# A change to a kernel

A Trainium2 kernel in Tile for eight cores. Each change is traced through the code before it is run; then its result is given, and at the end why.

## The inputs

From the reference program:

~~~python
kernel_name = 'mk_recurrent_d1_jaxref_r8_ba447c'
~~~

The reference program's inputs, by name, type and shape, before any split over the cores:

~~~text
L0_attn_x: bfloat16 [4, 1024, 128]
L0_attn_w_qkv: bfloat16 [128, 384]
L0_attn_b_qkv: bfloat16 [384]
L0_attn_w_out: bfloat16 [128, 128]
L0_attn_b_out: bfloat16 [128]
L0_ffn_gate_w: bfloat16 [16, 128]
L0_ffn_gate_bias: bfloat16 [16]
L0_ffn_Wg: bfloat16 [16, 64, 128]
L0_ffn_Wu: bfloat16 [16, 64, 128]
L0_ffn_Wd: bfloat16 [16, 128, 64]
L0_ffn_Ws_g: bfloat16 [128, 128]
L0_ffn_Ws_u: bfloat16 [128, 128]
L0_ffn_Ws_d: bfloat16 [128, 128]
~~~

## The kernel

This version passes the check below.

~~~python
from concourse import mybir, bass
BF = mybir.dt.bfloat16
F = mybir.dt.float32
I32 = mybir.dt.int32
AF = mybir.ActivationFunctionType
OP = mybir.AluOpType
AX = mybir.AxisListType
E = mybir.EngineType
NEG = -1.0e30
SCALE = 8 ** -0.5
BOUND = 60.0
def input_shard_spec():
    return {"L0_attn_x": (("core_a", "core_b"), None, None)}
def kernel(tc, ins, outs):
    nc = tc.nc
    with (
        tc.sbuf_pool(name="sb", bufs=1) as sb,
        tc.sbuf_pool(name="wk", bufs=3) as wk,
        tc.psum_pool(name="ps", bufs=1) as ps,
    ):
        with tc.manual_schedule():
            build(tc, nc, ins, outs[0], sb, wk, ps)
def build(tc, nc, ins, out, sb, wk, ps):
    V, S, G, T = nc.vector, nc.scalar, nc.gpsimd, nc.tensor
    def U(name, dt=F):
        return ps.tile([128, 2, 512 if dt is F else 1024], dt, name=name, tag="u", bufs=2)
    def P1(name, shape=(128, 512), dt=F):
        return ps.tile(list(shape), dt, name=name, tag="s", bufs=3)
    def mm(o, l, r, st, sp=True):
        return T.matmul(o, lhsT=l, rhs=r, start=st, stop=sp, skip_group_check=True)
    x = ins["L0_attn_x"]
    xs = sb.tile([128, 8, 128], BF, name="xs")
    xv = x[0].rearrange("(s p) d -> p s d", p=128)
    nc.sync.dma_start(out=xs[:, 0:2, :], in_=xv[:, 0:2, :])
    nc.scalar.dma_start(out=xs[:, 2:5, :], in_=xv[:, 2:5, :])
    nc.sync.dma_start(out=xs[:, 5:8, :], in_=xv[:, 5:8, :])
    S.preload_act_table_set("natural_log_exp_and_others")
    wqkv = sb.tile([128, 384], BF, name="wqkv")
    nc.scalar.dma_start(out=wqkv[:], in_=ins["L0_attn_w_qkv"][:, :])
    brow = sb.tile([1, 384], BF, name="brow")
    nc.sync.dma_start(out=brow[:], in_=ins["L0_attn_b_qkv"].rearrange("(o n) -> o n", o=1))
    gw = sb.tile([16, 128], BF, name="gw")
    nc.scalar.dma_start(out=gw[:], in_=ins["L0_ffn_gate_w"][:, :])
    wd = sb.tile([128, 16, 64], BF, name="wd")
    nc.sync.dma_start(out=wd[:], in_=ins["L0_ffn_Wd"].rearrange("e h i -> h e i"))
    wuN = sb.tile([128, 1, 1024], BF, name="wuN")
    nc.sync.dma_start_transpose(out=wuN[:], in_=ins["L0_ffn_Wu"].rearrange("e i h -> (e i) h"))
    wsT = [sb.tile([128, 1, 128], BF, name=f"wsT{i}") for i in range(3)]
    for i, k in ((1, "L0_ffn_Ws_u"), (0, "L0_ffn_Ws_g"), (2, "L0_ffn_Ws_d")):
        nc.sync.dma_start_transpose(out=wsT[i][:], in_=ins[k][:, :])
    wgN = sb.tile([128, 1, 1024], BF, name="wgN")
    nc.sync.dma_start_transpose(out=wgN[:], in_=ins["L0_ffn_Wg"].rearrange("e i h -> (e i) h"))
    gb = sb.tile([128, 16], BF, name="gb")
    nc.sync.dma_start(out=gb[:], in_=ins["L0_ffn_gate_bias"].rearrange("(o n) -> o n", o=1).to_broadcast([128, 16]))
    wo = sb.tile([128, 128], BF, name="wo")
    nc.sync.dma_start(out=wo[0:96, :], in_=ins["L0_attn_w_out"][32:128, :])
    nc.sync.dma_start(out=wo[96:128, :], in_=ins["L0_attn_w_out"][0:32, :])
    bo = sb.tile([1, 128], BF, name="bo")
    nc.sync.dma_start(out=bo[:], in_=ins["L0_attn_b_out"].rearrange("(o n) -> o n", o=1))
    par_sp = nc.sync.snap(nc.sync.partition_id() % 2)
    xo = sb.tile([128, 2, 256], BF, name="xo")
    for jp in range(2):
        for jj in range(2):
            nc.sync.dma_start(out=xo[64 * jj : 64 * jj + 64, jp, :].rearrange("t (e d) -> t e d", e=2),
                              in_=x[0, bass.ds(par_sp * 128 + 512 * jp + 256 * jj, 128)].rearrange("(t e) d -> t e d", e=2))
    fill = sb.tile([128, 512], BF, name="fill")
    V.memset(fill[:], 0.0)
    ones = sb.tile([1, 128], BF, name="ones")
    V.memset(ones[:], 1.0)
    qG = sb.tile([128, 4, 512], BF, name="qG")
    for a in range(4):
        V.memset(qG[:, a, :], 0.0)
    eps = sb.tile([128, 1], F, name="eps")
    V.memset(eps[:], 1e-5)
    par_v = nc.vector.snap(nc.vector.partition_id() % 2)
    vG = sb.tile([128, 8, 4, 9], BF, name="vG")
    V.memset(vG[:, :, :, 8:9], 1.0)
    vL = sb.tile([128, 8, 4, 25], BF, name="vL")
    V.memset(vL[:, :, :, 24:25], 1.0)
    gs8 = sb.tile([128, 4, 8], F, name="gs8")
    V.memset(gs8[:], NEG)
    idn = sb.tile([128, 128], BF, name="idn")
    G.memset(idn[:], 0.0)
    G.affine_select(out=idn[:], in_=idn[:], compare_op=OP.not_equal, fill=1.0, base=0, pattern=[[-1, 128]], channel_multiplier=1)
    xnT = sb.tile([128, 9 * 128], BF, name="xnT")
    G.memset(xnT[:, 0:128], 0.0)
    prow = sb.tile([1, 2, 4, 32], BF, name="prow")
    G.memset(prow[:], 0.0)
    c2 = sb.tile([1, 2], BF, name="c2")
    G.memset(c2[:, 0:1], NEG)
    G.memset(c2[:, 1:2], 0.0)
    for t, row in ((1, 27), (0, 9)):
        V.tensor_copy(prow[:, t, :, row : row + 1], c2[:, bass.ds(par_v, 1)].unsqueeze(1).to_broadcast([1, 4, 1]))
    wqk = sb.tile([128, 4, 4, 32], BF, name="wqk")
    G.memset(wqk[:], 0.0)
    bqk = sb.tile([1, 4, 4, 32], BF, name="bqk")
    G.memset(bqk[:], 0.0)
    G.memset(bqk[:, 0, :, 9:10], 1.0)
    G.memset(bqk[:, 1, :, 8:9], 1.0)
    G.memset(bqk[:, 2, :, 27:28], 1.0)
    G.memset(bqk[:, 3, :, 24:27], 1.0)
    wq, wk_, wv_ = wqkv[:, 0:128], wqkv[:, 128:256], wqkv[:, 256:384]
    bq, bk, bv = brow[:, 0:128], brow[:, 128:256], brow[:, 256:384]
    rm4 = sb.tile([128, 3, 4], F, name="rm4")
    G.memset(rm4[:], 1.0)
    G.affine_select(out=rm4[:], in_=rm4[:], compare_op=OP.is_ge, fill=0.0, base=0, pattern=[[-8, 3], [-32, 4]], channel_multiplier=1)
    G.affine_select(out=rm4[:], in_=rm4[:], compare_op=OP.is_ge, fill=0.0, base=7, pattern=[[8, 3], [32, 4]], channel_multiplier=-1)
    G.affine_select(out=rm4[:], in_=rm4[:], compare_op=OP.not_equal, fill=1.0, base=-24, pattern=[[-1, 3], [-32, 4]], channel_multiplier=1)
    G.affine_select(out=rm4[:], in_=rm4[:], compare_op=OP.not_equal, fill=1.0, base=-27, pattern=[[0, 3], [-32, 4]], channel_multiplier=1)
    rmask = sb.tile([128, 3], F, name="rmask")
    for i, src in ((1, wk_), (0, wq)):
        G.tensor_copy(wqk[:, 2 + i, :, 0:24], src[:, 32:128].rearrange("p (a d) -> p a d", a=4))
        G.tensor_copy(wqk[:, i, :, 0:8], src[:, 0:32].rearrange("p (a d) -> p a d", a=4))
    for i, src in ((0, bq), (1, bk)):
        G.tensor_copy(bqk[:, i, :, 0:8], src[:, 0:32].rearrange("p (a d) -> p a d", a=4))
        G.tensor_copy(bqk[:, 2 + i, :, 0:24], src[:, 32:128].rearrange("p (a d) -> p a d", a=4))
    w4 = wqk[:].rearrange("p t a c -> p t (a c)")
    b4 = bqk[:].rearrange("p t a c -> p t (a c)")
    pr = prow[:].rearrange("p t a c -> p t (a c)")
    maskL = sb.tile([128, 32], BF, name="maskL")
    G.memset(maskL[:], 3.0e38)
    for h in range(2):
        sl = maskL[64 * h : 64 * h + 64, :]
        G.affine_select(out=sl, in_=sl, compare_op=OP.is_ge, fill=0.0, base=0, pattern=[[-1, 32]], channel_multiplier=1)
        G.affine_select(out=sl, in_=sl, compare_op=OP.is_ge, fill=0.0, base=32, pattern=[[1, 32]], channel_multiplier=-1)
    hblk = sb.tile([128, 16], F, name="hblk")
    G.memset(hblk[:], 1.0)
    G.affine_select(out=hblk[:], in_=hblk[:], compare_op=OP.is_ge, fill=0.0, base=0, pattern=[[-8, 16]], channel_multiplier=1)
    G.affine_select(out=hblk[:], in_=hblk[:], compare_op=OP.is_ge, fill=0.0, base=7, pattern=[[8, 16]], channel_multiplier=-1)
    maskD = sb.tile([128, 128], BF, name="maskD")
    G.memset(maskD[:], 0.0)
    G.affine_select(out=maskD[:], in_=maskD[:], compare_op=OP.is_ge, fill=NEG, base=0, pattern=[[1, 128]], channel_multiplier=-1)
    r3 = sb.tile([96, 3], F, name="r3")
    G.memset(r3[:], 1.0)
    G.affine_select(out=r3[:], in_=r3[:], compare_op=OP.is_ge, fill=0.0, base=0, pattern=[[-32, 3]], channel_multiplier=1)
    G.affine_select(out=r3[:], in_=r3[:], compare_op=OP.is_ge, fill=0.0, base=31, pattern=[[32, 3]], channel_multiplier=-1)
    i3 = sb.tile([96, 32], BF, name="i3")
    G.tensor_tensor(i3[:], idn[0:96, 0:32], idn[0:96, 32:64], OP.add)
    G.tensor_tensor(i3[:], i3[:], idn[0:96, 64:96], OP.add)
    pg = ps.tile([128, 512], F, name="pg", tag="w", bufs=1)
    mm(pg[:], fill[:, 0:128], fill[:], True, False)
    def warm(n, cols=368):
        for i in range(n):
            mm(pg[:, 144 : 144 + cols], fill[:, 0:128], fill[:, 0:cols], False)
    warm(75, 70)
    bst = sb.tile([128, 8, 6], F, name="bst")
    mv = sb.tile([128, 8, 2], F, name="mv")
    lnv = sb.tile([128, 8], F, name="lnv")
    rstd = sb.tile([128, 8], F, name="rstd")
    nmr = sb.tile([128, 8], F, name="nmr")
    xn = sb.tile([128, 8, 128], BF, name="xn")
    tp = [P1(f"tp{h}", (128, 544), BF) for h in range(2)]
    wdT = sb.tile([128, 8, 128], BF, name="wdT")
    wdv = wd[:].rearrange("h e i -> h (e i)").rearrange("h (p r) -> h r p", r=8)
    wgv = wgN[:, 0, :].rearrange("d (p r) -> d r p", r=8)
    wuv = wuN[:, 0, :].rearrange("d (p r) -> d r p", r=8)
    def wgT(r):
        return wgv[:, r, :] if r < 8 else wsT[0][:, 0, :]
    def wuT(r):
        return wuv[:, r, :] if r < 8 else wsT[1][:, 0, :]
    def wdTr(r):
        return wdT[:, r, :] if r < 8 else wsT[2][:, 0, :]
    gwT = sb.tile([128, 16], BF, name="gwT")
    bcol = sb.tile([128, 8], F, name="bcol")
    bab = sb.tile([128, 2], F, name="bab")
    bvc = sb.tile([128, 1], BF, name="bvc")
    def rs(h):
        r = slice(4 * h, 4 * h + 4)
        S.activation(lnv[:, r], mv[:, r, 1], AF.Ln, bias=eps[:, 0:1])
        S.activation(rstd[:, r], lnv[:, r], AF.Exp, scale=-0.5)
    def nrm_s(lo, hi):
        V.scalar_tensor_tensor(nmr[:, lo:hi], mv[:, lo:hi, 0], -1.0, rstd[:, lo:hi], OP.mult, OP.mult)
        for s in range(lo, hi):
            S.activation(xn[:, s, :], xs[:, s, :], AF.Identity, bias=nmr[:, s : s + 1], scale=rstd[:, s : s + 1])
    def nrm_v(s):
        V.tensor_scalar(xn[:, s, :], xs[:, s, :], mv[:, s, 0:1], rstd[:, s : s + 1], OP.subtract, OP.mult)
    for s in range(4):
        V.bn_stats(bst[:, s, :], xs[:, s, :])
    for s in range(4):
        V.bn_aggr(mv[:, s, :], bst[:, s, :])
    rs(0)
    for s in range(4, 8):
        V.bn_stats(bst[:, s, :], xs[:, s, :])
    for s in range(4, 8):
        V.bn_aggr(mv[:, s, :], bst[:, s, :])
    nrm_s(0, 1)
    rs(1)
    for s in range(1, 4):
        nrm_v(s)
    nrm_s(6, 7)
    T.transpose(tp[1][:, 512:528], gw[:], idn[0:16, 0:16])
    for s in range(4):
        T.transpose(tp[0][:, 128 * s : 128 * s + 128], xn[:, s, :], idn[:])
    nrm_v(4)
    nrm_v(5)
    nrm_v(7)
    V.tensor_copy(xnT[:, bass.ds((1 - par_v) * 128, 512)], tp[0][:, 0:512])
    misc = P1("misc")
    for i, row in enumerate([b4[:, t, :] for t in range(4)] + [bq, bk]):
        mm(misc[:, i : i + 1], row, ones[:, 0:1], i == 0)
    mm(misc[0:96, 6:7], bv[:, 32:128], ones[:, 0:1], False)
    mm(misc[96:128, 6:7], bv[:, 0:32], ones[:, 0:1], False)
    wtp = ps.tile([128, 2, 1024], BF, name="wtp", tag="u", bufs=2)
    for r in range(8):
        T.transpose(wtp[:, 0, 128 * r : 128 * r + 128], wdv[:, r, :], idn[:])
    S.copy(wdT[:].rearrange("p r h -> p (r h)"), wtp[:, 0, :])
    for s in range(4, 8):
        T.transpose(tp[1][:, 128 * (s % 4) : 128 * (s % 4) + 128], xn[:, s, :], idn[:])
    warm(1)
    V.tensor_copy(xnT[:, bass.ds((1 - par_v) * 128 + 512, 512)], tp[1][:, 0:512])
    own = xnT[:, 128 : 128 + 1024].rearrange("p (j two t) -> p j two t", j=4, two=2)[:, :, 0, :]
    V.tensor_copy(bcol[:, 0:7], misc[:, 0:7])
    V.tensor_reduce(rmask[:], rm4[:], AX.X, OP.add)
    V.tensor_copy(gwT[:], tp[1][:, 512:528])
    qT = [sb.tile([128, 512], BF, name=f"qT{t}") for t in range(2)]
    kT = [sb.tile([128, 1024], BF, name=f"kT{t}") for t in range(2)]
    qL = sb.tile([128, 3, 512], BF, name="qL")
    bm = sb.tile([128, 4], F, name="bm")
    bmax = sb.tile([1, 1], F, name="bmax")
    flag = sb.tile([1, 1], I32, name="flag")
    lgv = misc[:, 64:128]
    def kproj(t):
        pk = U("pk")
        for hb in range(2):
            mm(pk[:, hb, :], w4[:, 2 * t + 1, :], xnT[:, 512 * hb : 512 * hb + 512], True, hb == 1)
        mm(pk[:, 0, 0:128], pr[:, t, :], ones[:], False)
        S.activation(kT[t][:], pk[:].rearrange("p b n -> p (b n)"), AF.Identity, bias=bcol[:, 2 * t + 1 : 2 * t + 2])
    def qproj(t):
        pq = P1("pq")
        mm(pq[:], w4[:, 2 * t, :], own, True)
        return pq
    e_ = sb.tile([128, 64], F, name="e_")
    na = sb.tile([128, 64], F, name="na")
    pc = [P1("pc0")]
    mm(pc[0][:], wk_, xnT[:, 0:512], True)
    pq1 = qproj(1)
    pc.append(U("pc1"))
    mm(pc[1][:, 0, :], wk_, xnT[:, 512:1024], True)
    S.activation(qT[1][:], pq1[:], AF.Identity, bias=bcol[:, 2:3])
    xnO = sb.tile([128, 512], BF, name="xnO")
    G.tensor_copy(xnO[:].rearrange("p (j t) -> p j t", j=4), own)
    for r in range(3):
        G.tensor_scalar(qL[:, r, :], qT[1][:], rmask[:, r : r + 1], 0.0, OP.mult, OP.add)
    V.tensor_reduce(bm[:, 0:1], pc[0][:], AX.X, OP.max, apply_absolute_value=True)
    V.tensor_reduce(bm[:, 3:4], pc[1][:, 0, :], AX.X, OP.max, apply_absolute_value=True)
    kproj(1)
    pcq = P1("pcq")
    mm(pcq[:], wq, own, True)
    for j in range(4):
        mm(lgv[:, 16 * j : 16 * j + 16], own[:, j, :], gwT[:], True)
    V.tensor_reduce(bm[:, 1:2], pcq[:], AX.X, OP.max, apply_absolute_value=True)
    V.scalar_tensor_tensor(bab[:], bcol[:, 4:6], -1.0, bcol[:, 4:6], OP.mult, OP.max)
    V.tensor_tensor(bm[:, 0:1], bm[:, 0:1], bm[:, 3:4], OP.max)
    V.tensor_tensor(bm[:, 0:1], bm[:, 0:1], bab[:, 1:2], OP.add)
    V.scalar_tensor_tensor(bm[:, 2:3], bm[:, 1:2], bab[:, 0:1], bm[:, 0:1], OP.add, OP.mult)
    kproj(0)
    mm(misc[0:1, 130:146], bm[:, 2:3], hblk[:], True)
    pq0 = qproj(0)
    V.tensor_copy(bvc[:], bcol[:, 6:7])
    V.tensor_reduce(bmax[:], misc[0:1, 130:146], AX.X, OP.max)
    V.tensor_scalar(flag[:], bmax[:], BOUND / SCALE, None, OP.is_lt)
    S.activation(qT[0][:], pq0[:], AF.Identity, bias=bcol[:, 0:1])
    for a in range(4):
        G.tensor_copy(qG[32 * a : 32 * a + 32, a, :], qT[0][32 * a : 32 * a + 32, :])
    S.activation(na[:], lgv, AF.Abs)
    S.activation(e_[:], na[:], AF.Exp, scale=-1.0)
    sc = sb.tile([128, 64], F, name="sc")
    rc = sb.tile([128, 64], F, name="rc")
    V.scalar_tensor_tensor(sc[:], lgv, 0.0, e_[:], OP.is_ge, OP.max)
    pw = U("pw")
    for g in (1, 0):
        for i in range(4):
            j, cp = (4 * g + i) // 2, i % 2
            for p2 in range(2):
                st = 128 * (2 * j + 1) + 64 * cp + 32 * p2 - 32
                mm(pw[64 * p2 : 64 * p2 + 64, g, 96 * i : 96 * i + 96], xnT[:, st : st + 64], wv_[:, 32:128], True)
    pv = P1("pv")
    for s in range(8):
        mm(pv[:, 32 * s : 32 * s + 32], xnT[:, 128 * s : 128 * s + 128], wv_[:, 0:32], True)
    for g in (1, 0):
        V.tensor_copy(vL[:, 4 * g : 4 * g + 4, :, 0:24].rearrange("p s a d -> p (s a) d"), pw[:, g, 0:384].rearrange("p (x d) -> p x d", d=24))
    S.copy(vG[:, :, :, 0:8].rearrange("p s h d -> p (s h) d"), pv[:, 0:256].rearrange("p (x d) -> p x d", d=8))
    warm(4)
    safe = nc.values_load(flag[0:1, 0:1], engines=(E.PE, E.DVE, E.Activation, E.Pool), min_val=0, max_val=1)
    with tc.If(safe == 0):
        true_max(tc, nc, sb, U, P1, mm, qT, kT, qL, qG, rmask, maskD, idn)
    sel16 = sb.tile([16, 128], BF, name="sel16")
    G.memset(sel16[:], 1.0)
    G.affine_select(out=sel16[:], in_=sel16[:], compare_op=OP.is_ge, fill=0.0, base=0, pattern=[[1, 128]], channel_multiplier=-8)
    G.affine_select(out=sel16[:], in_=sel16[:], compare_op=OP.is_ge, fill=0.0, base=7, pattern=[[-1, 128]], channel_multiplier=8)
    sf = sb.tile([128, 4, 4, 4], F, name="sf")
    hi = sb.tile([128, 16, 2], F, name="hi")
    s2 = sb.tile([128, 16, 2], F, name="s2")
    s1 = sb.tile([128, 4, 4], F, name="s1")
    m8 = sb.tile([128, 4, 8], F, name="m8")
    off = sb.tile([128, 4, 4], F, name="off")
    mk = sb.tile([128, 4, 16], F, name="mk")
    m9 = sb.tile([128, 4, 8], F, name="m9")
    sel = sb.tile([128, 4, 16], F, name="sel")
    ws = sb.tile([128, 4], F, name="ws")
    cw = sb.tile([128, 4, 16], BF, name="cw")
    cwT = sb.tile([16, 512], BF, name="cwT")
    cwb = sb.tile([128, 512], BF, name="cwb")
    up = sb.tile([128, 9, 512], BF, name="up")
    bo2 = sb.tile([1, 128], BF, name="bo2")
    sc4 = sc[:].rearrange("p (j e) -> p j e", j=4)
    sfx = sf[:].rearrange("p j g e -> p (j g) e")
    def route0():
        V.tensor_scalar(rc[:], e_[:], 1.0, None, OP.add)
        V.reciprocal(rc[:], rc[:])
    def route1():
        V.tensor_tensor(sc[:], sc[:], rc[:], OP.mult)
        V.tensor_tensor(sf[:].rearrange("p j g e -> p j (g e)"), sc4, gb[:].unsqueeze(1).to_broadcast([128, 4, 16]), OP.add)
    def route2():
        V.tensor_tensor(hi[:], sfx[:, :, 0:2], sfx[:, :, 2:4], OP.max)
        V.tensor_tensor(s2[:], sfx[:, :, 0:2], sfx[:, :, 2:4], OP.add)
        V.tensor_tensor(s1[:].rearrange("p j g -> p (j g)"), hi[:, :, 0], hi[:, :, 1], OP.add)
        V.tensor_tensor(s2[:, :, 0], s2[:, :, 0], s2[:, :, 1], OP.max)
    def route3():
        V.tensor_tensor(gs8[:, :, 0:4], s1[:], s2[:, :, 0].rearrange("p (j g) -> p j g", j=4), OP.max)
        for j in range(4):
            V.max(m8[:, j, :], gs8[:, j, :])
    def route4():
        V.tensor_tensor(off[:], gs8[:, :, 0:4], m8[:, :, 1:2].to_broadcast([128, 4, 4]), OP.is_lt)
    def route5():
        V.scalar_tensor_tensor(
            mk[:].rearrange("p j (g e) -> p (j g) e", g=4),
            off[:].rearrange("p j g -> p (j g)").unsqueeze(2).to_broadcast([128, 16, 4]),
            NEG, sfx, OP.mult, OP.add)
    def route6():
        for j in range(4):
            V.max(m9[:, j, :], mk[:, j, :])
    def route7():
        V.tensor_tensor(sel[:], mk[:], m9[:, :, 3:4].to_broadcast([128, 4, 16]), OP.is_ge)
    def route8():
        V.tensor_tensor(sel[:], sel[:], sc4, OP.mult)
    def route9():
        V.tensor_reduce(ws[:], sel[:], AX.X, OP.add)
    def route10():
        V.tensor_scalar(ws[:], ws[:], 1e-20, 0.4, OP.add, OP.mult)
    def route11():
        V.reciprocal(ws[:], ws[:])
    def route12():
        V.tensor_tensor(cw[:], sel[:], ws[:].unsqueeze(2).to_broadcast([128, 4, 16]), OP.mult)
    pcwb = [None, None]
    def cwt():
        pcwb[0] = P1("pcw", (128, 1024), BF)
        for j in range(4):
            T.transpose(pcwb[0][0:16, 128 * j : 128 * j + 128], cw[:, j, :], idn[:])
        V.tensor_copy(cwT[:], pcwb[0][0:16, 0:512])
    def cwbc():
        pcb = P1("pcb")
        mm(pcb[:], sel16[:], cwT[:], True)
        V.tensor_copy(cwb[:], pcb[:])
    def upm(r):
        pu = P1("pu")
        mm(pu[:], wuT(r), xnO[:], True)
        if r < 8:
            V.tensor_tensor(up[:, r, :], pu[:], cwb[:], OP.mult)
        else:
            V.tensor_copy(up[:, r, :], pu[:])
    def outbias():
        pbo = P1("pbo")
        mm(pbo[0:1, 0:128], bvc[:], wo[:], True)
        V.tensor_tensor(bo2[:], pbo[0:1, 0:128], bo[:], OP.add)
    ctxT = [sb.tile([128, 256], BF, name=f"ctxT{jp}") for jp in range(2)]
    acc = []
    po = []
    def l_scores(jp, ap):
        u = U("ul")
        for jj in range(2):
            for c in range(4):
                for b in range(2):
                    a = 2 * ap + b
                    q0 = 128 * (2 * jp + jj) + 32 * c
                    k0 = 128 * (2 * (2 * jp + jj) + 1) + 32 * (c - 1)
                    col = 192 * jj + 96 * (c // 2)
                    p0 = 64 * (c % 2)
                    mm(u[p0 : p0 + 64, b, col : col + 96], kT[1][32 * a : 32 * a + 32, k0 : k0 + 64],
                       qL[32 * a : 32 * a + 32, :, q0 : q0 + 32], True)
        return u, 384
    def l_mask(jp, ap, pt):
        v = pt[:, :, 0:384].rearrange("p b (x q) -> p b x q", q=32)
        V.tensor_tensor(v, v, maskL[:].unsqueeze(1).unsqueeze(1).to_broadcast([128, 2, 12, 32]), OP.min)
    def l_out(jp, ap, pt):
        if not acc:
            acc.extend(P1(f"acc{p2}") for p2 in range(2))
        for jj in range(2):
            for b in range(2):
                for c in range(4):
                    a = 2 * ap + b
                    p2, cp = c % 2, c // 2
                    col = 192 * jj + 96 * cp
                    o = 100 * (2 * jj + cp) + 25 * a
                    mm(acc[p2][0:96, o : o + 25], pt[64 * p2 : 64 * p2 + 64, b, col : col + 96],
                       vL[64 * p2 : 64 * p2 + 64, 2 * (2 * jp + jj) + cp, a, :], True)
    cL = [sb.tile([96, 2, 2, 2, 96], BF, name=f"cL{jp}") for jp in range(2)]
    rl = sb.tile([96, 2, 16], F, name="rl")
    rlm = sb.tile([96, 2, 16, 3], F, name="rlm")
    def l_norm(jp):
        av = [acc[p2][0:96, 0:400].rearrange("p (x n) -> p x n", n=25) for p2 in range(2)]
        for p2 in range(2):
            V.reciprocal(rl[:, p2, :], av[p2][:, :, 24])
        V.tensor_tensor(rlm[:].rearrange("p b x r -> p (b x) r"), rl[:].rearrange("p b x -> p (b x)").unsqueeze(2).to_broadcast([96, 32, 3]),
                        r3[:].unsqueeze(1).to_broadcast([96, 32, 3]), OP.mult)
        for p2 in range(2):
            V.tensor_tensor(cL[jp][:, :, :, p2, :].rearrange("p j c (a r d) -> p (j c) a r d", a=4, r=3),
                            acc[p2][0:96, 0:400].rearrange("p (x a n) -> p x a n", a=4, n=25)[:, :, :, 0:24].rearrange("p x a (r d) -> p x a r d", d=8),
                            rlm[:, p2, :, :].rearrange("p (x a) r -> p x a r", a=4).unsqueeze(4).to_broadcast([96, 4, 4, 3, 8]), OP.mult)
    def l_tr(jp):
        ptl = P1("ptl")
        for x in range(8):
            mm(ptl[0:96, 32 * x : 32 * x + 32], cL[jp][:, x // 4, (x // 2) % 2, x % 2, :], i3[:], True)
        V.tensor_copy(ctxT[jp][0:96, :], ptl[0:96, 0:256])
    def g_scores(hp, slots):
        u = U("ug")
        n = 0
        for s in slots:
            w = 512 - 128 * (s // 2)
            for b in range(2):
                mm(u[:, b, n : n + w], kT[0][:, 128 * s : 128 * s + 128], qG[:, 2 * hp + b, 512 - w : 512], True)
            n += w
        return u, n
    def g_mask(hp, slots, pt):
        n = 0
        for s in slots:
            if s % 2:
                v = pt[:, :, n : n + 128]
                G.affine_select(out=v, in_=v, compare_op=OP.is_ge, fill=0.0, base=0, pattern=[[0, 2], [1, 128]], channel_multiplier=-1)
            n += 512 - 128 * (s // 2)
    def g_out(hp, slots, pt):
        n = 0
        for s in slots:
            for b in range(2):
                a = 2 * hp + b
                for j in range(s // 2, 4):
                    c = n + 128 * (j - s // 2)
                    mm(pg[:, 36 * j + 9 * a : 36 * j + 9 * a + 9], pt[:, b, c : c + 128], vG[:, s, a, :], False)
            n += 512 - 128 * (s // 2)
    cG = [sb.tile([128, 2, 32], BF, name=f"cG{jp}") for jp in range(2)]
    rg = sb.tile([128, 2, 8], F, name="rg")
    def g_norm(jp):
        gv = pg[:, 72 * jp : 72 * jp + 72].rearrange("p (h n) -> p h n", n=9)
        V.reciprocal(rg[:, jp, :], gv[:, :, 8])
        V.tensor_tensor(cG[jp][:].rearrange("p j (h d) -> p (j h) d", d=8), gv[:, :, 0:8], rg[:, jp, :].unsqueeze(2).to_broadcast([128, 8, 8]), OP.mult)
    def g_tr(jp):
        ptg = P1("ptg", (128, 1024), BF)
        for jj in range(2):
            T.transpose(ptg[96:128, 128 * jj : 128 * jj + 128], cG[jp][:, jj, :], idn[:], tile_position=(0, 96))
        V.tensor_copy(ctxT[jp][96:128, :], ptg[96:128, 0:256])
    def oproj(jp):
        if not po:
            po.append(P1("po", (128, 2, 2, 128)))
        mm(po[0][:, jp, :, :], ones[:, 0:128], bo2[:].unsqueeze(1).to_broadcast([1, 2, 128]), jp == 0, False)
        for e in range(2):
            mm(po[0][:, jp, e, :], ctxT[jp][:].rearrange("d (t e) -> d e t", e=2)[:, e, :], wo[:], False)
    L = [("l", 1, 0), ("l", 1, 1), ("l", 0, 0), ("l", 0, 1)]
    GU = [("g", hp, sl) for sl in ((0,), (1,), (2,), (3,), (4, 5), (6, 7)) for hp in range(2)]
    units = [L[0], L[1], GU[0], GU[1], L[2], GU[2], GU[3], L[3]] + GU[4:]
    side = {
        0: [route0, route1, route2],
        1: [route3, outbias, route4, route5],
        2: [route6],
        3: [lambda: l_norm(1), route7, route8, route9],
        4: [route10, lambda: l_tr(1), lambda: upm(8), route11, route12],
        5: [cwt],
        6: [cwbc],
        7: [lambda: upm(0)],
        8: [lambda: upm(1)],
        9: [lambda: l_norm(0), lambda: upm(2)],
        10: [lambda: l_tr(0), lambda: upm(3)],
        11: [lambda: upm(4)],
        12: [lambda: upm(5)],
        13: [lambda: g_norm(0), lambda: upm(6)],
        14: [lambda: g_tr(0), lambda: upm(7)],
        15: [lambda: oproj(0)],
    }
    every = [sb.tile([128, 8, 256], BF, name=f"every{h}") for h in range(2)]
    mine = [sb.tile([128, 256], BF, name=f"mine{h}") for h in range(2)]
    with tc.collective(replica_groups=[list(range(8))], shared_outs=[e[:] for e in every], sems=2) as cc:
        sco = {}
        def scores(i):
            if i < len(units):
                t = units[i]
                sco[i] = l_scores(*t[1:]) if t[0] == "l" else g_scores(*t[1:])
        pts = {}
        def outp(i):
            t = units[i]
            (l_out if t[0] == "l" else g_out)(*t[1:], pts[i])
        scores(0)
        scores(1)
        due = {}
        for i in range(len(units)):
            due.setdefault(i + 1, []).append(i)
        for i in range(len(units)):
            u, n = sco[i]
            t = units[i]
            pt = pts[i] = wk.tile([128, 2, 512], BF, name="pt", bufs=4)
            S.activation(pt[:, :, 0:n], u[:, :, 0:n], AF.Exp, scale=SCALE)
            (l_mask if t[0] == "l" else g_mask)(*t[1:], pt)
            scores(i + 2)
            for k in due.get(i, []):
                outp(k)
            for f in side.get(i, []):
                f()
        for k in due.get(len(units), []):
            outp(k)
        act = sb.tile([128, 2, 9, 256], BF, name="act")
        order = [8, 0, 1, 2, 3, 4, 5, 6, 7]
        steps = [(h, r) for h in (0, 1) for r in order]
        hg = {}
        py = {}
        def hgm(k):
            if k >= len(steps):
                return
            h, r = steps[k]
            if k % 4 == 0:
                hg["t"] = U("hg")
            hg[k] = hg["t"][:, (k % 4) // 2, 256 * (k % 2) : 256 * (k % 2) + 256]
            mm(hg[k], wgT(r), xnO[:, 256 * h : 256 * h + 256], True)
        def down(k):
            h, r = steps[k]
            if r == 8:
                py[h] = P1(f"py{h}", (128, 2, 128))
                for e in range(2):
                    mm(py[h][:, e, :], xnO[:, 256 * h : 256 * h + 256].rearrange("d (t e) -> d e t", e=2)[:, e, :], idn[:], e == 0, False)
            av = act[:, h, r, :].rearrange("d (t e) -> d e t", e=2)
            for e in range(2):
                mm(py[h][:, e, :], av[:, e, :], wdTr(r), False, r == 7)
        gt = sb.tile([128, 2, 256], BF, name="gt")
        vo = sb.tile([128, 2, 256], F, name="vo")
        def finish(h):
            S.activation(gt[:, h, :], py[h][:].rearrange("p e d -> p (e d)"), AF.Silu)
            V.tensor_tensor(vo[:, h, :], gt[:, h, :], po[0][:, h, :, :].rearrange("p e d -> p (e d)"), OP.mult)
            V.tensor_tensor(mine[h][:], vo[:, h, :], xo[:, h, :], OP.add)
            cc.remote_dma_broadcast_einops(every[h][:], mine[h][:], remote_sem=cc.sems[h], repeat="R p f -> S p R f")
        g_norm(1)
        for k in range(6):
            hgm(k)
        g_tr(1)
        oproj(1)
        for k, (h, r) in enumerate(steps):
            sg = wk.tile([128, 256], BF, name="sg")
            S.activation(sg[:], hg[k], AF.Silu)
            V.tensor_tensor(act[:, h, r, :], sg[:], up[:, r, 256 * h : 256 * h + 256], OP.mult)
            hgm(k + 6)
            down(k)
            if k == 10:
                finish(0)
        finish(1)
        ov = out.rearrange("b (h jj p t e) d -> h jj p t b (e d)", h=2, jj=2, p=2, e=2)
        for h in (0, 1):
            cc.wait_inc(cc.sems[h], 16, acquire=[every[h][:]])
            ev = every[h][:].rearrange("(jj t) (b p) f -> jj p t b f", jj=2, p=2)
            for jj in range(2):
                for p in range(2):
                    (nc.sync if jj == 0 else nc.scalar).dma_start(out=ov[h, jj, p], in_=ev[jj, p])
def true_max(tc, nc, sb, U, P1, mm, qT, kT, qL, qG, rmask, maskD, idn):
    V, G, T = nc.vector, nc.gpsimd, nc.tensor
    band = sb.tile([128, 160], BF, name="band")
    G.memset(band[:], 0.0)
    G.affine_select(out=band[:], in_=band[:], compare_op=OP.is_ge, fill=NEG, base=0, pattern=[[1, 160]], channel_multiplier=-1)
    G.affine_select(out=band[:], in_=band[:], compare_op=OP.is_ge, fill=NEG, base=32, pattern=[[-1, 160]], channel_multiplier=1)
    selm = sb.tile([16, 2, 4, 32], BF, name="selm")
    G.memset(selm[:], 0.0)
    G.affine_select(out=selm[:, 0, :, 8:9], in_=selm[:, 0, :, 8:9], compare_op=OP.not_equal, fill=1.0, base=0, pattern=[[-1, 4], [0, 1]], channel_multiplier=1)
    G.affine_select(out=selm[:, 1, :, 24:27], in_=selm[:, 1, :, 24:27], compare_op=OP.not_equal, fill=1.0, base=-4, pattern=[[-3, 4], [-1, 3]], channel_multiplier=1)
    kL = sb.tile([128, 3, 1024], BF, name="kL")
    for r in range(3):
        V.tensor_scalar(kL[:, r, :], kT[1][:], rmask[:, r : r + 1], None, OP.mult)
    pt = P1("fpt", (128, 1024), BF)
    fu = [U("fu0"), U("fu1")]
    nm = sb.tile([128, 16], F, name="nm")
    nmb = sb.tile([128, 16], BF, name="nmb")
    mT = sb.tile([16, 512], BF, name="mT")
    for j in range(4):
        ns = 2 * j + 2
        for a in range(4):
            u = fu[a % 2]
            uf = u[:].rearrange("p b n -> p (b n)")
            for lo in range(0, ns, 4):
                hi = min(lo + 4, ns)
                mm(uf[:, 128 * lo : 128 * hi], qT[0][32 * a : 32 * a + 32, 128 * j : 128 * j + 128], kT[0][32 * a : 32 * a + 32, 128 * lo : 128 * hi], True, hi != ns)
            mm(uf[:, 128 * ns - 128 : 128 * ns], maskD[:], idn[:], False)
            V.tensor_reduce(nm[:, a : a + 1], uf[:, 0 : 128 * ns], AX.X, OP.max)
        for a in range(4):
            u = fu[a % 2]
            k0 = 128 * (2 * j + 1) - 32
            mm(u[:, 0, 0:480], idn[:], band[:].unsqueeze(1).to_broadcast([128, 3, 160]), True, False)
            mm(u[:, 0, 0:480], qT[1][32 * a : 32 * a + 32, 128 * j : 128 * j + 128], kL[32 * a : 32 * a + 32, :, k0 : k0 + 160], False)
            V.tensor_reduce(nm[:, 4 + 3 * a : 7 + 3 * a], u[:, 0, 0:480].rearrange("p (r n) -> p r n", r=3), AX.X, OP.max)
        V.tensor_scalar(nmb[:], nm[:], -1.0, None, OP.mult)
        T.transpose(pt[0:16, 0:128], nmb[:], idn[:])
        V.tensor_copy(mT[:, 128 * j : 128 * j + 128], pt[0:16, 0:128])
    for t in range(2):
        mm(fu[t][:, 0, :], selm[:, t, :, :].rearrange("p a c -> p (a c)"), mT[:], True)
        V.tensor_tensor(qT[t][:], qT[t][:], fu[t][:, 0, :], OP.add)
    for r in range(3):
        V.tensor_scalar(qL[:, r, :], qT[1][:], rmask[:, r : r + 1], None, OP.mult)
    for a in range(4):
        V.tensor_copy(qG[32 * a : 32 * a + 32, a, :], qT[0][32 * a : 32 * a + 32, :])
~~~

## The check

Each version is built for the chip and then run in the instruction-level simulator with its race detector on. The run must end, and the outputs must be finite and agree with the reference within bounds. A version can fail by a data race, a semaphore race, a deadlock, NaN or inf, wrong values, a read of memory that it has not written, or a refusal by the build. The simulator fills memory that was never written with NaN and refuses most reads of bytes that still belong to an earlier tile. Tile gives a tile its slot at its first write; tiles of one tag take their slots in the order in which the code first writes them, while other ready work may be reordered; a deadlock over slots is found when the kernel is built.

## Change 1, to the kernel above

~~~diff
--- before.py
+++ after.py
@@ -266,21 +266,16 @@
     S.activation(e_[:], na[:], AF.Exp, scale=-1.0)
     sc = sb.tile([128, 64], F, name="sc")
     rc = sb.tile([128, 64], F, name="rc")
-    V.scalar_tensor_tensor(sc[:], lgv, 0.0, e_[:], OP.is_ge, OP.max)
-    pw = U("pw")
+    pw = {g: P1(f"pw{g}", (128, 384)) for g in (1, 0)}
     for g in (1, 0):
         for i in range(4):
             j, cp = (4 * g + i) // 2, i % 2
             for p2 in range(2):
                 st = 128 * (2 * j + 1) + 64 * cp + 32 * p2 - 32
-                mm(pw[64 * p2 : 64 * p2 + 64, g, 96 * i : 96 * i + 96], xnT[:, st : st + 64], wv_[:, 32:128], True)
-    pv = P1("pv")
+                mm(pw[g][64 * p2 : 64 * p2 + 64, 96 * i : 96 * i + 96], xnT[:, st : st + 64], wv_[:, 32:128], True)
     for s in range(8):
-        mm(pv[:, 32 * s : 32 * s + 32], xnT[:, 128 * s : 128 * s + 128], wv_[:, 0:32], True)
-    for g in (1, 0):
-        V.tensor_copy(vL[:, 4 * g : 4 * g + 4, :, 0:24].rearrange("p s a d -> p (s a) d"), pw[:, g, 0:384].rearrange("p (x d) -> p x d", d=24))
-    S.copy(vG[:, :, :, 0:8].rearrange("p s h d -> p (s h) d"), pv[:, 0:256].rearrange("p (x d) -> p x d", d=8))
-    warm(4)
+        mm(pg[:, 144 + 32 * s : 176 + 32 * s], xnT[:, 128 * s : 128 * s + 128], wv_[:, 0:32], False)
+    S.copy(vG[:, :, :, 0:8].rearrange("p s h d -> p (s h) d"), pg[:, 144:400].rearrange("p (x d) -> p x d", d=8))
     safe = nc.values_load(flag[0:1, 0:1], engines=(E.PE, E.DVE, E.Activation, E.Pool), min_val=0, max_val=1)
     with tc.If(safe == 0):
         true_max(tc, nc, sb, U, P1, mm, qT, kT, qL, qG, rmask, maskD, idn)
@@ -305,7 +300,10 @@
     bo2 = sb.tile([1, 128], BF, name="bo2")
     sc4 = sc[:].rearrange("p (j e) -> p j e", j=4)
     sfx = sf[:].rearrange("p j g e -> p (j g) e")
+    def vcopy(g):
+        V.tensor_copy(vL[:, 4 * g : 4 * g + 4, :, 0:24].rearrange("p s a d -> p (s a) d"), pw[g][:].rearrange("p (x d) -> p x d", d=24))
     def route0():
+        V.scalar_tensor_tensor(sc[:], lgv, 0.0, e_[:], OP.is_ge, OP.max)
         V.tensor_scalar(rc[:], e_[:], 1.0, None, OP.add)
         V.reciprocal(rc[:], rc[:])
     def route1():
@@ -487,8 +485,11 @@
         def outp(i):
             t = units[i]
             (l_out if t[0] == "l" else g_out)(*t[1:], pts[i])
+        vcopy(1)
+        vcopy(0)
         scores(0)
         scores(1)
+        warm(3)
         due = {}
         for i in range(len(units)):
             due.setdefault(i + 1, []).append(i)
@@ -568,7 +569,6 @@
     kL = sb.tile([128, 3, 1024], BF, name="kL")
     for r in range(3):
         V.tensor_scalar(kL[:, r, :], kT[1][:], rmask[:, r : r + 1], None, OP.mult)
-    pt = P1("fpt", (128, 1024), BF)
     fu = [U("fu0"), U("fu1")]
     nm = sb.tile([128, 16], F, name="nm")
     nmb = sb.tile([128, 16], BF, name="nmb")
@@ -590,8 +590,8 @@
             mm(u[:, 0, 0:480], qT[1][32 * a : 32 * a + 32, 128 * j : 128 * j + 128], kL[32 * a : 32 * a + 32, :, k0 : k0 + 160], False)
             V.tensor_reduce(nm[:, 4 + 3 * a : 7 + 3 * a], u[:, 0, 0:480].rearrange("p (r n) -> p r n", r=3), AX.X, OP.max)
         V.tensor_scalar(nmb[:], nm[:], -1.0, None, OP.mult)
-        T.transpose(pt[0:16, 0:128], nmb[:], idn[:])
-        V.tensor_copy(mT[:, 128 * j : 128 * j + 128], pt[0:16, 0:128])
+        mm(fu[0][0:16, 0, 0:128], nmb[:], idn[:], True)
+        V.tensor_copy(mT[:, 128 * j : 128 * j + 128], fu[0][0:16, 0, 0:128])
     for t in range(2):
         mm(fu[t][:, 0, :], selm[:, t, :, :].rearrange("p a c -> p (a c)"), mT[:], True)
         V.tensor_tensor(qT[t][:], qT[t][:], fu[t][:, 0, :], OP.add)
~~~

### Trace

1. The diff, hunk by hunk.
 - Hunk 1: the `sc` op leaves this place. `pw` turns from one tag "u" tile (two banks) into two tag "s" tiles, `pw1` and `pw0`, shape (128, 384). `pv` disappears and its eight matmuls go to `pg[:, 144:400]` with start False. The two vL copies and `warm(4)` leave; the vG copy reads `pg`.
 - Hunk 2: `vcopy(g)` is new; `route0` begins with the `sc` op, which reads `lgv`, that is `misc[:, 64:128]`.
 - Hunk 3: `vcopy(1)`, `vcopy(0)` come before `scores(0)`; `warm(3)` follows `scores(1)`.
 - Hunks 4 and 5: `true_max` loses its "s" tile `fpt`; its transpose becomes a matmul into `fu[0][0:16, 0, 0:128]`.

2. Banks and slots. Tag "u" has 2 slots of two banks, "s" has 3 of one, "w" has 1: 4 + 3 + 1 = 8 banks, as before. `pw1` needs 384 × 4 = 1536 bytes, inside a 2048-byte bank.
 First writes for tag "s" run: tp1 (the `gw` transpose precedes the tp0 ones), tp0, misc, pc0, pq1, pcq, pq0, pw1, pw0, then acc0, acc1, pbo.
 misc now holds its slot until `route0`. The other two pass from tp0/tp1 to pc0 and pq1, then pcq and pq0. pcq ends at its abs-max reduce into `bm[:, 1:2]`, pq0 at the `qT[0]` activation. Both readers are written ahead of the pw matmuls, so pw1 and pw0 obtain slots. All three are then occupied by misc, pw1 and pw0.

3. Question: does anything ask for an "s" slot while all three are held? Of what lies between the pw matmuls and `vcopy`, only the `If` ever asked for an "s" slot. Its one request was `pt = P1("fpt", ...)`, which is deleted; `fu0` and `fu1` are tag "u", where pc1 and both pk tiles have had their last readers (`bm[:, 3:4]` and the two `kT` activations). `pw` no longer sits in "u".
 After the `If`: `vcopy(1)` and `vcopy(0)` free two slots. At i=0, `scores(0..2)` use "u" only, then `side[0]` runs `route0`, whose first op is the last reader of misc. At i=1 `outp(0)` writes acc0 and acc1, and `outbias` takes the third slot as pbo.
 On VectorE, the vcopies wait for PE matmuls issued earlier; `l_mask` waits for exp, which waits for `scores`, and that needs no VectorE result still ahead. `route0` waits on `e_`, made before the `If`. No cycle can be built from these edges. From i=3 on, acc0/acc1 plus one rotating slot is the old arrangement.

4. Question: does `pg[:, 144:400]` give pv exactly? Opening write: `mm(pg[:], fill[:, 0:128], fill[:], True, False)`, all 512 columns, all 128 partitions, value 0, bits set. `warm(75, 70)` adds 0 to columns 144:214, `warm(1)` adds 0 to 144:512.
 pv s=0 goes to 144:176, s=3 to 240:272, s=7 to 368:400. Each column range is written once, with start False; per the Trainium skill's PSUM page a matmul without `first_mm` adds where the bit is set and overwrites where it is clear. The sum is 0 + product, and either branch would give the same number.
 Could another start True clear bits there? The bank belongs to tag "w" alone, and all later writes into `pg` (`warm`, `g_out`) pass False. None does.

5. Question: do `warm(3)` or `g_out` disturb the vG copy? `warm(3)` writes 144:512 after `S.copy(vG..., pg[:, 144:400])` in program order. This write-after-read is tracked by Tile, by bank, so PE waits for ScalarE. The added value is 0 in any case. `g_out` uses 36*j + 9*a + 9 ≤ 108 + 27 + 9 = 144, so its last column is 143: disjoint from 144. The bank is shared, but TensorE against ScalarE is serialised per bank. `g_norm` reads 0:144 only, unaffected by pv.

6. The split pw. For g=1, i=0: j = 4//2 = 2, cp=0, p2=0: st = 128*5 − 32 = 608, output rows 0:64, columns 0:96. i=3, p2=1: j=3, cp=1, st = 896 + 64 + 32 − 32 = 960, rows 64:128, columns 288:384. For g=0, i=0: st=96. All 384 columns and both halves are written, so `pw[g][:]` reads nothing unwritten.
 Each write is one-shot with start True; clearing bits leaves neighbours' data alone. `vcopy` views it as x=16, d=24, matching vL's 4 slots × 4 heads × 24. PSUM to SBUF bf16 on VectorE is legal.
 First reader of vL: `l_out(1, 0)` at i=1 reads slots 2*(2+jj)+cp, that is 4..7, supplied by `vcopy(1)`; L[2] and L[3] read 0..3, supplied by `vcopy(0)`. Column 24 was memset at the start.

7. The moved `sc` op: first use of `sc` is `route1`'s multiply, after `route0` on the same engine with Tile's tracking. misc has not been reallocated before it, by step 3. It has one PSUM input (`lgv`) and one SBUF input (`e_`), within the one-PSUM-input rule. `sc4` is only a view made at build time. No reader sits between the old and new positions.

8. `true_max`. `mm(fu[0][0:16, 0, 0:128], nmb[:], idn[:], True)`: lhsT is [128, 16], rhs [128, 128], so out is [16, 128] = nmb transposed. Values are bf16 times 1 plus finite zeros, exact in fp32, so the copy to bf16 `mT` matches the old transpose.
 What is overwritten in fu[0] at that moment? Its last use was a=2 of the band loop, reduced into `nm[:, 10:13]`; `nmb` depends on that reduce. Next j, a=0 begins `uf[:, 0:...]` with start True: j=0 has 256 columns; j=3 has lo=0 and lo=4, one start per bank, so the cleared bits do not matter. The mask matmul then accumulates where the fresh write set bits. After j=3, `mm(fu[0][:, 0, :], selm...)` starts again with True, ordered behind the copy to mT. Rows 0:16 suit mT's 16 partitions.

9. Waits removed with the deleted blocks: pv's slot wait and pw's "u" wait. `scores(0)` now gets a "u" slot from pk or fu tiles, whose readers Tile follows. The dropped warm matmul carried zeros only.

10. Weighing. The riskiest new access is the full hold on tag "s" by misc, pw1 and pw0 across the `If`; deleting `pt = P1("fpt", ...)` and having `route0` run before `outbias` closes it. The second is accumulation into `pg`, closed by its opening zero write with start True. No step found a failure, so the forecast is that the version passes, with a small remainder for tile lifetimes across the `If`.

Verdict before the run: it passes the check (chance of passing: 88 in 100).

### Result

The version passed the check.

## Why change 1 passed

A near version deadlocked:

~~~text
concourse.bass_interp.DeadlockException: Deadlock detected!
Tile fpt_499 (needed by I-478, BassTileConditionalBlock from kernel.py::280) is waiting for a slot of tag 's' of pool 'ps' (bufs=3); all of that tag's slots are held by misc_350, pw0_439, pw1_438.
If the tiles on a line above must be live at the same time, raise bufs= for their tag or give some of them another tag.
Core 0, ins I-633, InstMemset from kernel.py::283 deadlocked waiting for instruction I-478, BassTileConditionalBlock from kernel.py::280 to start in instruction I-633
[cut]
~~~

From that version to this one:

~~~diff
--- before.py
+++ after.py
@@ -570,5 +570,4 @@
     for r in range(3):
         V.tensor_scalar(kL[:, r, :], kT[1][:], rmask[:, r : r + 1], None, OP.mult)
-    pt = P1("fpt", (128, 1024), BF)
     fu = [U("fu0"), U("fu1")]
     nm = sb.tile([128, 16], F, name="nm")
@@ -592,6 +591,6 @@
             V.tensor_reduce(nm[:, 4 + 3 * a : 7 + 3 * a], u[:, 0, 0:480].rearrange("p (r n) -> p r n", r=3), AX.X, OP.max)
         V.tensor_scalar(nmb[:], nm[:], -1.0, None, OP.mult)
-        T.transpose(pt[0:16, 0:128], nmb[:], idn[:])
-        V.tensor_copy(mT[:, 128 * j : 128 * j + 128], pt[0:16, 0:128])
+        mm(fu[0][0:16, 0, 0:128], nmb[:], idn[:], True)
+        V.tensor_copy(mT[:, 128 * j : 128 * j + 128], fu[0][0:16, 0, 0:128])
     for t in range(2):
         mm(fu[t][:, 0, :], selm[:, t, :, :].rearrange("p a c -> p (a c)"), mT[:], True)
~~~

The change makes `misc`, `pw1` and `pw0` hold all three slots of tag "s" across `tc.If(safe == 0)`. misc is held because its last reader, `V.scalar_tensor_tensor(sc[:], lgv, ...)`, moved into `route0`; pw1 and pw0 are held because their readers became `vcopy(1)` and `vcopy(0)`. All of those stand after the `If`.

The near version still asked for a fourth "s" tile inside the block, `pt = P1("fpt", (128, 1024), BF)`. Its message says so: `fpt_499` waits for a slot of tag 's' with bufs=3, all held by `misc_350, pw0_439, pw1_438`. The block cannot start, and the releasing reads come after it, so nothing frees a slot.

This version deletes that request and transposes with `mm(fu[0][0:16, 0, 0:128], nmb[:], idn[:], True)`. `fu[0]` is a tag "u" tile, whose earlier holders have had their last readers. Its old contents are already reduced into `nm` when the matmul overwrites them, and the next j opens with start True. The deciding rule, that a tile waits for a slot of its tag until the holders are released, is in the message.

On a chip. No chip run of this version is shown, and a pass in the simulator leaves that open.

The trace in hindsight. The forecast was right. Steps 2 and 3 decided it: they count misc, pw1 and pw0 as the three holders, the same three that the message names, and identify the deleted `fpt` as the only further request before the vcopies. Step 8 settles the replacement transpose: `nmb` needs the reduce of a=2 (columns 10 to 12 of `nm`) before `fu[0]` is overwritten. Recounted: 4 + 3 + 1 banks, 1536 bytes per pw tile, st values 608, 960 and 96, and 143 as the last column of `g_out` all hold. The pass settles the doubt left over tile lifetimes across the `If`; it does not show whether the test's inputs entered the `true_max` arm.

To carry over. When a change moves a PSUM tile's last reader past a conditional block, count the slots of its tag held across the block and add every tile of that tag which the block itself first writes.
